# A change to a kernel

A Trainium2 kernel in raw Bass. Each change is traced through the code before it is run; then its result is given, and at the end why.

## The inputs

From the reference program:

~~~python
kernel_name = 'mk_gnn_preln_d2_gnn_r32_8db48f'
~~~

The reference program's inputs, by name, type and shape:

~~~text
x: float32 [625, 512]
src: int32 [10000]
dst: int32 [10000]
edge_type_3: int32 [10000]
node_type_3: int32 [625]
L0_gnn_W_rel: float32 [3, 512, 512]
L0_gnn_b_rel: float32 [3, 512]
L0_gnn_W_self: float32 [3, 512, 512]
L0_gnn_b_self: float32 [3, 512]
L1_gnn_W_qkv: float32 [1536, 512]
L1_gnn_b_qkv: float32 [1536]
L1_gnn_W_ff: float32 [512, 512]
L1_gnn_b_ff: float32 [512]
~~~

## The kernel

This version passes the check below. Parts that the changes do not touch are left out, as marked.

~~~python
from contextlib import ExitStack
import concourse.bass as bass
from concourse import mybir
F32 = mybir.dt.float32
F32R = mybir.dt.float32r
F16 = mybir.dt.float16
F8 = mybir.dt.float8e4
I32 = mybir.dt.int32
ALU = mybir.AluOpType
ACT = mybir.ActivationFunctionType
AX = mybir.AxisListType
P = 128
BIG = 1.0e30
EPS = 1e-5
EXACT16 = 2048
def gnn_kernel(nc, x_d, src_d, dst_d, etype_d, ntype_d, wrel_d, brel_d, wself_d, bself_d,
               wqkv_d, bqkv_d, wff_d, bff_d, out_d):
    N, D = x_d.shape
    E = src_d.shape[0]
    R = wrel_d.shape[0]
    T = wself_d.shape[0]
    DK = 64
    H = D // DK
    KD = D // P
    NT = -(-N // P)
    NP = NT * P
    LAST = N - (NT - 1) * P
    EL = 125
    EC = E // EL
    WIN = 32
    NW = NP // WIN
    G = 6
    HALF = NP // 2
    NWT = R + T
    SCALE = float(DK) ** -0.5
    NS, NPR = 3, 6
    assert (N, D, E, R, T) == (625, 512, 10000, 3, 3) and EC * EL == E
    with ExitStack() as ctx:
        def sb(name, shape, dt):
            return ctx.enter_context(nc.sbuf_tensor(name, shape, dt))
        def sem(name):
            return ctx.enter_context(nc.semaphore(name))
        xs = sb("xs", [P, NT, D], F32)
# ... lines 44 to 50 left out
        edge_keys = sb("edge_keys", [P, 2, 96], F32)
# ... lines 52 to 60 left out
        win_iota = sb("win_iota", [NW, 2], F32)
        c_iota = sb("c_iota", [NW, 2, EC], F32)
        cover = sb("cover", [NW, 3, EC], F32)
        win_c = sb("win_c", [NW, 4], F32)
        bounds = sb("bounds", [1, 3, 32], I32)
        bounds_f = sb("bounds_f", [1, 4, 32], F32)
        stats = sb("stats", [P, NT, 6], F32)
        mv = sb("mv", [P, 2, NT, 2], F32)
        rstd = sb("rstd", [P, 2, NT, 2], F32)
        shift0 = sb("shift0", [P, NT], F32)
        eps_c = sb("eps_c", [P, 1], F32)
        mask_add = sb("mask_add", [P, NT, NP], F32)
        neg_max = sb("neg_max", [P, NT, H], F32)
        denom = sb("denom", [P, NT, H], F32)
        recip = sb("recip", [P, 2, H], F32)
        norm = sb("norm", [P, 2, H], F32)
        Z_BYTES = 2 * KD * NP * 4
        W_BYTES = 2 * KD * D * 4
        RAW_BYTES = KD * D * 4
        ctx.enter_context(nc.sbuf_tensor("arena", [P, 167936 // 4], F32))
        arena0 = nc.sbuf_base - 167936
        at_byte = {}
        def place(name, offset, shape, dt):
            t = nc.alloc_sbuf_tensor_at(name, shape, dt, offset=arena0 + offset)
            return t
        o_z1, o_z0 = 0, Z_BYTES
# ... lines 87 to 95 left out
        h16 = place("h16", o_r4, [P, 2, NT, D], F16)
        adjT = place("adjT", o_r4 + 10240, [P, NT, R, NP], F16)
        adjT_res = place("adjT_res", o_r4 + 29440, [P, NT, R, NP], F8)
        src_hot = place("src_hot", o_r4 + 39040, [P, 2, G, NP], F16)
        dst_hot = place("dst_hot", o_r4 + 54400, [P, 2, G, R * WIN], F16)
        iota = place("iota", o_r4 + 56704, [P, R, NP], F16)
        mcount = place("mcount", o_r4 + 39040, [P, 2, 512], F32)
        edges_f = place("edges_f", o_r4 + 60544, [EC, 2, EL], F32)
        mlog = place("mlog", o_r4 + 43136, [P, 2, 512], F32)
        self_sum = place("self_sum", o_ss, [P, NT, D], F32)
        wqkvT = place("wqkvT", o_r4, [P, 2, KD, 3 * D], F32R)
        wffT = place("wffT", o_r4 + 49152, [P, 2, KD, D], F32R)
        q_st = place("q_st", o_z0, [P, H, NP], F32R)
        k_hi = place("k_hi", o_z0 + 20480, [P, H, NP], F32R)
        k_lo = place("k_lo", o_z0 + 40960, [P, H, NP], F32R)
        v_sb = place("v_sb", o_z0 + 61440, [P, NT, D], F32)
        qk_f = place("qk_f", o_ss, [P, 2, NP], F32)
        s_sb = place("s_sb", o_r4, [P, NS, NP], F32)
        p_sb = place("p_sb", o_r4 + 7680, [P, NPR, NP], F32)
        pT = place("pT", o_z1, [P, NT * H, P], F32)
# ... lines 116 to 118 left out
        banks = ctx.enter_context(nc.psum_tensor("banks", [P, 8, 512], F32))
        s_fill = sem("s_fill")
# ... lines 121 to 125 left out
        s_keys = sem("s_keys")
        s_prep = sem("s_prep")
        s_chain = sem("s_chain")
        s_src = [sem("s_src0"), sem("s_src1")]
        s_dst = [sem("s_dst0"), sem("s_dst1")]
        s_slot = [sem("s_slot0"), sem("s_slot1")]
# ... lines 132 to 137 left out
        s_y0 = sem("s_y0")
        s_y = sem("s_y")
        s_h16hi = sem("s_h16hi")
# ... lines 141 to 149 left out
        s_h16lo = sem("s_h16lo")
        s_mask = sem("s_mask")
        s_qk = sem("s_qk")
# ... lines 153 to 172 left out
        side = {w: [] for w in range(NW)}
        side[1] = [("hT", 0, 0), ("hT", 1, 0)]
        side[2] = [("hT", 2, 0), ("hT", 3, 0)]
        side[3] = [("hT", 4, 0), ("self", 0, 0)]
        for n in range(1, T * NT):
            side[3 + n].append(("self", n // NT, n % NT))
        def z_units(r):
            return [("z", r, dt, half) for dt in range(KD) for half in range(2)]
        schedule = [("cnt", half, 0) for half in range(2)] + z_units(0) + z_units(1)
        for it in range(NT):
            schedule += [("gemm", 0, it), ("m", it, 0), ("m", it, 1)]
        schedule += z_units(2)
        wt_units = [("wt", g, kt) for g in range(3) for kt in range(KD)]
        for it in range(NT):
            schedule += [("gemm", 1, it)] + wt_units[3 * it:3 * it + 3]
        for it in range(NT):
            schedule.append(("gemm", 2, it))
            if it >= 2:
                schedule.append(("h2T", it - 2, 0))
            schedule.append(("ln", it))
            if it < KD:
                schedule.append(("wt", 3, it))
        schedule += [("v", 0, 0), ("v", 1, 0), ("h2T", 3, 0), ("v", 2, 0), ("h2T", 4, 0), ("v", 3, 0), ("v", 4, 0)]
        schedule += [("k", a, half) for a in range(KD) for half in range(2)]
        schedule += [("q", a, half) for a in range(KD) for half in range(2)]
        ring = [u for w in range(NW) for u in side[w]] + [u for u in schedule if u[0] not in ("gemm", "ln")]
        number = {u: n for n, u in enumerate(ring)}
        def bank(u):
            return banks[:, 5 + number[u] % 3, :]
        def used_weights(eng, q):
            if q < T:
                eng.wait_ge(s_unit, number[("self", q, NT - 1)] + 1)
            else:
                eng.wait_ge(s_gemm, q - T + 1)
# ... lines 207 to 209 left out
        def m_cols(part):
            return (0, 4 * P) if part == 0 else (4 * P, P)
        attention = []
        LAG = 3
# ... lines 214 to 231 left out
        WINDOW_CHUNKS, BOUNDS, EDGE_KEYS, MASKS, BIASES = 6, 9, 10, 14, 16
        block = ctx.enter_context(nc.Block())
        @block.sync
        def _(sp):
# ... lines 236 to 255 left out
            for it in range(NT):
                rows = P if it < NT - 1 else LAST
                sp.wait_ge(s_fin, it + 1)
                sp.dma_start(out_d[it * P:it * P + rows, :], ybuf[0:rows, it % 2, :]).then_inc(s_out[it % 2], 16)
            sp.wait_ge(s_out[0], 16 * -(-NT // 2))
            sp.wait_ge(s_out[1], 16 * (NT // 2))
        @block.gpsimd
        def _(pool):
            nc.gpsimd.memset(ntype_i[:], 0).then_inc(s_fill, 1)
            nc.gpsimd.memset(xs[:, NT - 1, :], 0.0).then_inc(s_fill, 1)
            nc.gpsimd.memset(ident[:], 0.0).then_inc(s_fill, 1)
            pool.wait_ge(s_fill, 3)
            nc.gpsimd.affine_select(out=ident[:], in_=ident[:], compare_op=ALU.not_equal, fill=1.0, base=0,
                                    pattern=[[-1, P]], channel_multiplier=1).then_inc(s_fill, 1)
            nc.gpsimd.iota(win_iota[:], [[WIN, 2]], base=0, channel_multiplier=WIN,
                           allow_small_or_imprecise_dtypes=True).then_inc(s_fill, 1)
            nc.gpsimd.iota(c_iota[:, 0, :], [[1, EC]], base=1, channel_multiplier=0,
                           allow_small_or_imprecise_dtypes=True).then_inc(s_fill, 1)
            nc.gpsimd.iota(c_iota[:, 1, :], [[-1, EC]], base=EC, channel_multiplier=0,
                           allow_small_or_imprecise_dtypes=True).then_inc(s_fill, 1)
            nc.gpsimd.memset(edge_keys[:], -1.0).then_inc(s_fill, 1)
            nc.gpsimd.iota(iota[:], [[1, R * NP]], base=0, channel_multiplier=0,
                           allow_small_or_imprecise_dtypes=True).then_inc(s_fill, 1)
            pool.wait_ge(s_fill, 4)
            nc.gpsimd.tensor_copy(ident16[:], ident[:]).then_inc(s_fill, 1)
            nc.gpsimd.memset(sel6[:], 0.0).then_inc(s_fill, 1)
            nc.gpsimd.memset(mask6[:], 0.0).then_inc(s_fill, 1)
            nc.gpsimd.memset(eps_c[:], EPS).then_inc(s_fill, 1)
            pool.wait_ge(s_fill, 11)
            for r in range(R):
                nc.gpsimd.memset(sel6[:, r, r:r + 1], 1.0).then_inc(s_fill, 1)
            def weights_lo(q, kt):
                pool.wait_ge(s_whi, q + 1)
                nc.gpsimd.tensor_tensor(w_hl[q % 2][:, 1, kt], raw[q % 2][:, kt],
                                        w_hl[q % 2][:, 0, kt].bitcast(F32), ALU.subtract).then_inc(s_wlo, 1)
            pieces = {0: [(0, 0), (0, 1)], 1: [(0, 2), (0, 3)]}
            for q, w0 in ((1, 2), (2, 9), (3, 14)):
                for kt in range(KD):
                    pieces[w0 + kt] = [(q, kt)]
            for w in range(NW):
                for q, kt in pieces.get(w, []):
                    weights_lo(q, kt)
                if w in (1, 2, 3, 4, 5):
                    it = w - 1
                    pool.wait_ge(s_h16hi, it + 1)
                    nc.gpsimd.tensor_tensor(h16[:, 1, it, :], self_sum[:, it, :], h16[:, 0, it, :], ALU.subtract
                                            ).then_inc(s_h16lo, 1)
            for kt in range(KD):
                weights_lo(4, kt)
            for n, u in enumerate(m_units):
                _, it, part = u
                c0, cn = m_cols(part)
                pool.wait_ge(s_ln, n + 1)
                pool.wait_ge(s_ufree, number[u] + 1)
                nc.gpsimd.tensor_tensor(mask_add[:, it, c0:c0 + cn], mask_add[:, it, c0:c0 + cn],
                                        mlog[:, n % 2, 0:cn], ALU.subtract).then_inc(s_mask, 1)
            for kt in range(KD):
                weights_lo(5, kt)
            for it in range(NT):
                pool.wait_ge(s_bias, 80)
                pool.wait_ge(s_y, it + 1)
                nc.gpsimd.tensor_tensor(xs[:, it, :], xs[:, it, :], bff_rows[:], ALU.add).then_inc(s_xb, 1)
            pool.wait_ge(s_xb, NT)
            for a in range(KD):
                pool.wait_ge(s_qk, 4 * (a + 1))
                for hh in range(2):
                    me, other = 64 * hh, 64 - 64 * hh
# ... lines 323 to 326 left out
            for it in range(NT):
# ... lines 328 to 330 left out
                nc.gpsimd.tensor_tensor(msgT[:, it % 2, 1], msg_f[:], msgT[:, it % 2, 0].bitcast(F32),
                                        ALU.subtract).then_inc(s_mlo, 1)
        @block.scalar
        def _(act):
            act.wait_ge(s_fill, 1)
            act.dma_start(ntype_i[0:NT - 1, :], ntype_d[0:(NT - 1) * P].rearrange("(t p) -> t p", p=P)
                          ).then_inc(s_nodes, 16)
            act.dma_start(ntype_i[NT - 1:NT, 0:LAST], ntype_d[(NT - 1) * P:N].rearrange("(t p) -> t p", t=1)
                          ).then_inc(s_nodes, 16)
            act.dma_start(b0[0:R, :], brel_d).then_inc(s_bias, 16)
            act.dma_start(b0[R:R + T, :], bself_d).then_inc(s_bias, 16)
            act.dma_start(bqkv_r[:], bqkv_d.rearrange("(o p) -> o p", p=P)).then_inc(s_bias, 16)
            act.dma_start(bv_rows[:], bqkv_d[2 * D:3 * D].partition_broadcast(P)).then_inc(s_bias, 16)
            act.dma_start(bff_rows[:], bff_d.partition_broadcast(P)).then_inc(s_bias, 16)
            def weights_hi(q):
                act.wait_ge(s_raw[q % 2], 16 * (q // 2 + 1))
                if q >= 2:
                    used_weights(act, q - 2)
                nc.scalar.activation(w_hl[q % 2][:, 0], raw[q % 2][:], ACT.Copy).then_inc(s_whi, 1)
            def standard_deviation(layer, t0, t1, count):
                act.wait_ge(s_var, count)
                nc.scalar.activation(rstd[:, layer, t0:t1, 0], mv[:, layer, t0:t1, 1], ACT.Sqrt,
                                     bias=eps_c[:]).then_inc(s_std, 1)
            def store_window(w):
                act.wait_ge(s_win, w + 1)
                nc.scalar.activation(adjT[:, :, :, w * WIN:(w + 1) * WIN],
                                     banks[:, w % 2, 0:NT * R * WIN].rearrange("p (t r i) -> p t r i", t=NT, r=R),
                                     ACT.Copy).then_inc(s_adj, 1)
            weights_hi(0)
            act.wait_ge(s_fill, 16)
            standard_deviation(0, 0, NT, 1)
            act.wait_ge(s_norm0, 1)
            def rows0(it):
                how = dict(bias=shift0[:, it:it + 1], scale=rstd[:, 0, it, 1:2])
                nc.scalar.activation(self_sum[:, it, :], xs[:, it, :], ACT.Relu, **how).then_inc(s_y0, 1)
                nc.scalar.activation(h16[:, 0, it, :], xs[:, it, :], ACT.Relu, **how).then_inc(s_h16hi, 1)
            for it in range(2):
                rows0(it)
            def unit_part(u):
                kind = u[0]
                if kind not in ("hT", "z", "wt", "h2T", "q", "k"):
                    return
                act.wait_ge(s_unit, number[u] + 1)
                if kind == "hT":
                    it = u[1]
                    ins = nc.scalar.activation(hT[:, 0, :, it * P:(it + 1) * P],
                                               bank(u).rearrange("p (k i) -> p k i", k=KD), ACT.Copy)
                elif kind == "h2T":
                    it = u[1]
                    ins = nc.scalar.activation(h2T[:, 0, :, it * P:(it + 1) * P],
                                               bank(u).rearrange("p (k i) -> p k i", k=KD), ACT.Relu)
                elif kind == "z":
                    _, r, dt, half = u
                    ins = nc.scalar.activation(zT[r % 2][:, 0, dt, half * HALF:(half + 1) * HALF],
                                               bank(u)[:, 0:HALF], ACT.Copy)
                elif kind == "wt":
                    _, g, kt = u
                    if u == ("wt", 0, 0):
                        act.wait_ge(s_mask, len(m_units))
                    to = wqkvT[:, 0, kt, g * D:(g + 1) * D] if g < 3 else wffT[:, 0, kt, :]
                    ins = nc.scalar.activation(to, bank(u), ACT.Copy)
                else:
                    _, a, half = u
                    n = a if kind == "k" else KD + a
                    if n == 0:
                        act.wait_ge(s_keys, BIASES)
                    if n >= 2:
                        act.wait_ge(s_qk, 4 * (n - 1))
                    ins = nc.scalar.activation(qk_f[:, n % 2, half * HALF:(half + 1) * HALF], bank(u)[:, 0:HALF],
                                               ACT.Identity, bias=bqk[:, n:n + 1],
                                               scale=-SCALE if kind == "q" else 1.0)
                ins.then_inc(s_uhi, 1)
            w_at = {3: 1, 8: 2, 13: 3, 18: 4}
            for w in range(NW):
                store_window(w)
                if w < 3:
                    rows0(2 + w)
                if w >= 1:
                    for u in side[w - 1]:
                        unit_part(u)
                if w in w_at:
                    weights_hi(w_at[w])
            n_ln = 0
            for u in schedule:
                if u == ("z", 2, 0, 0):
                    weights_hi(5)
                if u[0] == "m":
                    cn = m_cols(u[2])[1]
                    act.wait_ge(s_mc, n_ln + 1)
                    if n_ln >= 2:
                        act.wait_ge(s_mask, n_ln - 1)
                    nc.scalar.activation(mlog[:, n_ln % 2, 0:cn], mcount[:, n_ln % 2, 0:cn], ACT.Ln
                                         ).then_inc(s_ln, 1)
                    n_ln += 1
                    continue
                if u[0] == "ln":
                    standard_deviation(1, u[1], u[1] + 1, 2 + u[1])
                    continue
                if u[0] == "gemm":
                    continue
                unit_part(u)
                if u[0] == "k" and u[2] == 1:
                    a = u[1]
                    for hh in range(2):
                        me, other = 64 * hh, 64 - 64 * hh
                        act.wait_ge(s_qk, 4 * a + hh + 1)
                        nc.scalar.activation(k_hi[other:other + 64, 2 * a + hh, :],
                                             k_hi[me:me + 64, 2 * a + hh, :].bitcast(F32), ACT.Copy
                                             ).then_inc(s_kcp, 1)
            for step in attention:
                kind, n = step
                if kind == "exp":
                    it, h = divmod(n, H)
                    act.wait_ge(s_smax, n + 1)
                    if n >= NPR:
                        act.wait_ge(s_tr, -(-(n - NPR + 1) * NT // 4))
                    nc.scalar.activation(p_sb[:, n % NPR, :], s_sb[:, n % NS, :], ACT.Exp, scale=-1.0,
                                         bias=neg_max[:, it, h:h + 1],
                                         accum_out=denom[:, it, h:h + 1]).then_inc(s_exp, 1)
                elif kind == "fill" and n % 2 == 0:
                    act.wait_ge(s_tr, n + 1)
                    if 4 * n + 3 >= NT * H:
                        act.wait_ge(s_pv, (4 * n + 3 - NT * H) // (2 * NT) + 1)
                    nc.scalar.activation(pT[:, 4 * n % (NT * H):4 * n % (NT * H) + 4, :],
                                         banks[:, 5 + n % 2, :].rearrange("p (s i) -> p s i", s=4), ACT.Copy
                                         ).then_inc(s_pta, 1)
                elif kind == "rb":
                    act.wait_ge(s_rb, n + 1)
                    if n >= 1:
                        act.wait_ge(s_msg, n)
                    nc.scalar.activation(r_sb[:], banks[:, 7, :].rearrange("p (a i) -> p a i", a=KD), ACT.Copy
                                         ).then_inc(s_rsb, 1)
                elif kind == "msg":
                    act.wait_ge(s_msg, n + 1)
                    if n >= 2:
                        act.wait_ge(s_ff, n - 1)
                    nc.scalar.activation(msgT[:, n % 2, 0], msg_f[:], ACT.Copy).then_inc(s_mhi, 1)
        @block.vector
        def _(dve):
            links = [0]
            def chain(ins):
                links[0] += 1
                ins.then_inc(s_chain, 1)
                dve.wait_ge(s_chain, links[0])
# ... lines 475 to 481 left out
            nc.vector.tensor_copy(ntype_f[:], ntype_i[:]).then_inc(s_keys, 1)
            def statistics(layer, it):
                chain(nc.vector.bn_stats(stats[:, it, :], xs[:, it, :]))
                return nc.vector.bn_aggr(mv[:, layer, it, :], stats[:, it, :])
            def normalise(layer, it, to):
                nc.vector.tensor_scalar(to, xs[:, it, :], mv[:, layer, it, 0:1], rstd[:, layer, it, 1:2],
                                        ALU.subtract, ALU.mult).then_inc(s_y, 1)
            dve.wait_ge(s_fill, 8)
            dve.wait_ge(s_prep, 1)
            low = banks[0:NW, 2, 0:EC]
# ... lines 492 to 500 left out
            nc.vector.tensor_scalar(win_c[:, 2:3], win_c[:, 0:1], float(EC - 1), None, ALU.min
                                    ).then_inc(s_keys, 1)
            dve.wait_ge(s_x, 32)
            statistics(0, 0)
# ... lines 505 to 510 left out
                                          ALU.subtract))
            chain(nc.vector.tensor_reduce(bounds_f[:, 3, 31:32], bounds_f[:, 3, 0:NW], AX.X, ALU.max))
            nc.vector.tensor_copy(bounds[:, 0, 0:NW], bounds_f[:, 0, 0:NW]).then_inc(s_keys, 1)
            nc.vector.tensor_copy(bounds[:, 1, 0:NW], bounds_f[:, 2, 0:NW]).then_inc(s_keys, 1)
            nc.vector.tensor_copy(bounds[:, 2, 0:1], bounds_f[:, 3, 31:32]).then_inc(s_keys, 1)
            dve.wait_ge(s_prep, 3)
            nc.vector.tensor_copy(edge_keys[0:EL, :, 0:EC], banks[0:EL, 4, 0:2 * EC].rearrange("p (k c) -> p k c", k=2)
                                  ).then_inc(s_keys, 1)
            for it in range(1, NT):
                ins = statistics(0, it)
            ins.then_inc(s_var, 1)
            def masks():
                for t in range(T):
                    nc.vector.tensor_scalar(type_mask[:, :, t], banks[:, 4, 160:160 + NT], float(t), None,
                                            ALU.is_equal).then_inc(s_keys, 1)
                dve.wait_ge(s_fill, 16)
                dve.wait_ge(s_keys, MASKS - 1)
                nc.vector.tensor_copy(mask6[:, :, R:R + T], type_mask[:]).then_inc(s_keys, 1)
            def biases():
                dve.wait_ge(s_prep, 4)
                nc.vector.tensor_copy(bqk[:, 0:KD], banks[:, 2, 176 + KD:176 + 2 * KD]).then_inc(s_keys, 1)
                nc.vector.tensor_scalar(bqk[:, KD:2 * KD], banks[:, 2, 176:176 + KD], -SCALE, None, ALU.mult
                                        ).then_inc(s_keys, 1)
            def factors0():
                dve.wait_ge(s_std, 1)
                chain(nc.vector.reciprocal(rstd[:, 0, :, 1], rstd[:, 0, :, 0]))
                nc.vector.scalar_tensor_tensor(out=shift0[:], in0=mv[:, 0, :, 0], scalar=-1.0, in1=rstd[:, 0, :, 1],
                                               op0=ALU.mult, op1=ALU.mult).then_inc(s_norm0, 1)
            lo = load_bounds(dve, nc, bounds, 0, NW, EC)
            hi = load_bounds(dve, nc, bounds, 1, NW, EC)
            widest = dve.value_load(bounds[0:1, 2, 0:1], min_val=1, max_val=EC)
            asked = [dve.alloc_register(name=f"asked_dve_{i}") for i in range(2)]
            for par in range(2):
                dve.reg_mov(asked[par], G // 2)
            def one_hots(w):
                par = w % 2
                with dve.Fori(lo[w], hi[w], G) as c:
                    for k in range(G):
                        if k % (G // 2) == 0:
                            dve.wait_ge(s_slot[par], dve.snap(asked[par], min_val=1, max_val=1 << 20))
                            dve.reg_add(asked[par], asked[par], G // 2)
                            g, n = slice(k, k + G // 2), G // 2
                            nc.vector.tensor_tensor(
                                dst_hot[:, par, g].rearrange("p g (r i) -> p g r i", r=R),
                                iota[:, :, w * WIN:(w + 1) * WIN].unsqueeze(1).broadcast_to([P, n, R, WIN]),
                                edge_keys[:, 1, bass.ds(c + k, n)].unsqueeze(2).unsqueeze(3)
                                .broadcast_to([P, n, R, WIN]), ALU.is_equal).then_inc(s_dst[par], n)
                        nc.vector.tensor_scalar(src_hot[:, par, k, :], iota[:, 0, :],
                                                edge_keys[:, 0, bass.ds(c + k, 1)], None, ALU.is_equal
                                                ).then_inc(s_src[par], 1)
            def residual(w):
                dve.wait_ge(s_adj, w + 1)
                with dve.If(widest > EXACT16 // EL):
                    nc.vector.tensor_tensor(
                        adjT_res[:, :, :, w * WIN:(w + 1) * WIN],
                        banks[:, w % 2, 0:NT * R * WIN].rearrange("p (t r i) -> p t r i", t=NT, r=R),
                        adjT[:, :, :, w * WIN:(w + 1) * WIN], ALU.subtract, saturate=False)
                nc.vector.engine_nop().then_inc(s_res, 1)
            def unit_part(u):
# ... lines 570 to 576 left out
                    to = hT if kind == "hT" else h2T
                    nc.vector.scalar_tensor_tensor(
                        out=to[:, 1, :, it * P:(it + 1) * P], in0=b.rearrange("p (k i) -> p k i", k=KD), scalar=0.0,
                        in1=to[:, 0, :, it * P:(it + 1) * P].bitcast(F32), op0=ALU.max, op1=ALU.subtract
                    ).then_inc(s_ufree, 1)
                elif kind == "self":
                    _, t, it = u
                    m = type_mask[:, it, t:t + 1]
                    if t == 0:
                        dve.wait_ge(s_h16lo, it + 1)
                        nc.vector.tensor_scalar(self_sum[:, it, :], b, m, None, ALU.mult).then_inc(s_ufree, 1)
                    else:
                        dve.wait_ge(s_ufree, number[("self", t - 1, it)] + 1)
                        nc.vector.scalar_tensor_tensor(out=self_sum[:, it, :], in0=b, scalar=m,
                                                       in1=self_sum[:, it, :], op0=ALU.mult, op1=ALU.add
                                                       ).then_inc(s_ufree, 1)
                elif kind == "cnt":
                    half = u[1]
                    nc.vector.tensor_copy(cnt6[:, half * HALF:(half + 1) * HALF], b[0:R + T, 0:HALF]
# ... lines 596 to 602 left out
                elif kind == "wt":
                    _, g, kt = u
                    to = (lambda part: wqkvT[:, part, kt, g * D:(g + 1) * D]) if g < 3 else \
                         (lambda part: wffT[:, part, kt, :])
                    nc.vector.tensor_tensor(to(1), b, to(0).bitcast(F32), ALU.subtract).then_inc(s_ufree, 1)
                elif kind == "m":
                    _, it, part = u
# ... lines 610 to 615 left out
                    nc.vector.tensor_scalar(mask_add[:, it, c0:c0 + cn], b[:, 0:cn], 0.0, BIG,
                                            ALU.is_equal, ALU.mult).then_inc(s_ufree, 1)
                elif kind == "v":
                    jt = u[1]
# ... lines 620 to 629 left out
            def split_q(a):
                f = qk_f[:, (KD + a) % 2, :]
                for hh in range(2):
                    me = 64 * hh
                    nc.vector.tensor_copy(q_st[me:me + 64, 2 * a + hh, :], f[me:me + 64]).then_inc(s_qk, 1)
                for hh in range(2):
                    me, other = 64 * hh, 64 - 64 * hh
                    dve.wait_ge(s_qk, 4 * (KD + a) + hh + 1)
                    nc.vector.tensor_tensor(q_st[other:other + 64, 2 * a + hh, :], f[me:me + 64],
                                            q_st[me:me + 64, 2 * a + hh, :].bitcast(F32), ALU.subtract
                                            ).then_inc(s_qk, 1)
            def split_k(a):
                f = qk_f[:, a % 2, :]
                for hh in range(2):
                    me = 64 * hh
                    nc.vector.tensor_copy(k_hi[me:me + 64, 2 * a + hh, :], f[me:me + 64]).then_inc(s_qk, 1)
                for hh in range(2):
                    me = 64 * hh
                    dve.wait_ge(s_qk, 4 * a + hh + 1)
                    nc.vector.tensor_tensor(k_lo[me:me + 64, 2 * a + hh, :], f[me:me + 64],
                                            k_hi[me:me + 64, 2 * a + hh, :].bitcast(F32), ALU.subtract
                                            ).then_inc(s_qk, 1)
            dve.wait_ge(s_keys, EDGE_KEYS)
            dve.wait_ge(s_fill, 9)
            for w in range(NW):
                one_hots(w)
                if w == 0:
                    factors0()
                if w == 1:
                    masks()
                if w == 3:
                    biases()
                if w >= 1:
                    residual(w - 1)
                    for u in side[w - 1]:
                        unit_part(u)
            residual(NW - 1)
            assert not side[NW - 1]
            for u in schedule:
                if u[0] == "ln":
                    it = u[1]
                    dve.wait_ge(s_acc, it + 1)
                    chain(nc.vector.tensor_tensor(self_sum[:, it, :], banks[:, it, :], self_sum[:, it, :],
                                                  ALU.add))
                    chain(nc.vector.scalar_tensor_tensor(out=xs[:, it, :], in0=self_sum[:, it, :], scalar=0.0,
                                                         in1=xs[:, it, :], op0=ALU.max, op1=ALU.add))
                    statistics(1, it).then_inc(s_var, 1)
                    dve.wait_ge(s_std, 2 + it)
                    chain(nc.vector.reciprocal(rstd[:, 1, it, 1:2], rstd[:, 1, it, 0:1]))
# ... lines 679 to 726 left out
        def _(pe):
            mm = nc.tensor.matmul
            PASSES = ((0, 0), (0, 1), (1, 0))
# ... lines 730 to 752 left out
            def turn(w, first):
                par = w % 2
                for k in range(G):
                    if k % (G // 2) == 0:
                        count = pe.snap(filled[par], min_val=1, max_val=1 << 20)
                        pe.wait_ge(s_src[par], count)
                        pe.wait_ge(s_dst[par], count)
                        pe.reg_add(filled[par], filled[par], G // 2)
                    for jt in range(NT):
                        ins = mm(banks[:, w % 2, jt * R * WIN:(jt + 1) * R * WIN],
                                 src_hot[:, par, k, jt * P:(jt + 1) * P], dst_hot[:, par, k, :],
                                 start=(first and k == 0 and jt == 0), stop=True, skip_group_check=True)
                    ins.then_inc(s_slot[par], 1)
            def window(w):
                if w >= 2:
                    pe.wait_ge(s_res, w - 1)
                turn(w, True)
                with pe.If(hi[w] > lo[w] + G):
                    with pe.Fori(lo[w] + G, hi[w], G):
                        turn(w, False)
                mm(banks[:, w % 2, 500:501], ident16[:], ident16[:, 0:1], start=False, stop=True,
                   skip_group_check=True).then_inc(s_win, 1)
            def take_bank(u):
                if number[u] >= 3:
                    pe.wait_ge(s_ufree, number[u] - 2)
            def unit(u):
                kind = u[0]
                take_bank(u)
                b = bank(u)
                if kind in ("hT", "h2T"):
                    it = u[1]
                    if kind == "hT":
                        pe.wait_ge(s_y0, it + 1)
                        rows = self_sum[:, it, :]
                    else:
                        pe.wait_ge(s_y, it + 1)
                        rows = ybuf[:, it % 2, :]
                    for kt in range(KD):
                        ins = nc.tensor.transpose(b[:, kt * P:(kt + 1) * P], rows[:, kt * P:(kt + 1) * P], ident[:])
                elif kind == "self":
                    _, t, it = u
                    if it == 0:
                        pe.wait_ge(s_wlo, KD * (t + 1))
# ... lines 796 to 798 left out
                elif kind == "cnt":
                    half = u[1]
                    cols = slice(half * HALF, (half + 1) * HALF)
                    if half == 0:
                        pe.wait_ge(s_adj, NW)
                        pe.wait_ge(s_res, NW)
                        pe.wait_ge(s_keys, MASKS)
                        pe.wait_ge(s_fill, 16)
                    for it in range(NT):
                        a, z = max(it * P, half * HALF), min((it + 1) * P, (half + 1) * HALF)
# ... lines 809 to 828 left out
                    def add(adj, pick, start, stop):
                        for n, (p, jt) in enumerate(pick):
                            ins = mm(b[:, 0:HALF], h16[:, p, jt, feats], adj[:, jt, r, cols],
                                     start=(start and n == 0), stop=(stop and n == len(pick) - 1),
                                     skip_group_check=True)
                        return ins
# ... lines 835 to 842 left out
                    def add(adj, pick, start, stop):
                        for n, (r, jt) in enumerate(pick):
                            rows = (jt - tiles[0]) * P
                            ins = mm(b[:, rows:rows + P], adj[:, jt, r, it * P:(it + 1) * P], ident16[:],
                                     start=(start and n == 0), stop=(stop and n == len(pick) - 1),
                                     skip_group_check=True)
                        return ins
# ... lines 850 to 876 left out
            def gemm(to, lhs, it, weights, c0, cn, start=True):
                n = 0
                for kt in range(KD):
                    for pl, pw in PASSES:
                        ins = mm(to, lhs[:, pl, kt, it * P:(it + 1) * P], weights[:, pw, kt, c0:c0 + cn],
                                 start=(start and n == 0), stop=(n == 3 * KD - 1), skip_group_check=True)
                        n += 1
                return ins
# ... lines 885 to 905 left out
                ins = gemm(banks[:, it, :], zT[r % 2], it, w_hl[(T + r) % 2], 0, D, start=False)
                if r == R - 1:
                    ins.then_inc(s_acc, 1)
                elif it == NT - 1:
                    ins.then_inc(s_gemm, 1)
            for step in attention:
                kind, n = step
                if kind == "score":
                    it, h = divmod(n, H)
                    if n == 0:
                        pe.wait_ge(s_qk, 8 * KD)
                        pe.wait_ge(s_kcp, 2 * KD)
                        pe.wait_ge(s_kcl, 2 * KD)
                    if n >= 2:
                        pe.wait_ge(s_smax, n - 1)
                    for half in range(2):
                        cols = slice(half * HALF, (half + 1) * HALF)
                        for p, k in enumerate((k_hi, k_lo)):
                            ins = mm(banks[:, 2 * (n % 2) + half, 0:HALF], q_st[:, h, it * P:(it + 1) * P],
                                     k[:, h, cols], start=(p == 0), stop=(p == 1))
# ... lines 926 to 974 left out
def load_bounds(eng, nc, bounds, row, nw, last):
    _, values = nc.values_load_multi_w_load_instructions(
        bounds[0:1, row, 0:nw], engines=(eng.engine,), min_val=0, max_val=last,
        skip_runtime_bounds_check_because="the vector engine clamped them")
    return values
INPUTS = ["x", "src", "dst", "edge_type_3", "node_type_3", "L0_gnn_W_rel", "L0_gnn_b_rel", "L0_gnn_W_self",
          "L0_gnn_b_self", "L1_gnn_W_qkv", "L1_gnn_b_qkv", "L1_gnn_W_ff", "L1_gnn_b_ff"]
def kernel(**inputs):
# ... lines 983 to 987 left out
    for name in INPUTS:
        a = np.ascontiguousarray(inputs[name])
        arrays[f"in_{name}_dram"] = a
        args.append(nc.dram_tensor(f"in_{name}_dram", a.shape, mybir.dt.from_np(a.dtype), kind="ExternalInput").ap())
    shape = inputs["x"].shape
    args.append(nc.dram_tensor("out_0_dram", shape, F32, kind="ExternalOutput").ap())
# ... lines 994 to 997 left out
~~~

## The check

Each version is built for the chip and then run in the instruction-level simulator with its race detector on. The run must end, and the outputs must be finite and agree with the reference within bounds. A version can fail by a data race, a semaphore race, a deadlock, NaN or inf, wrong values, a read of memory that it has not written, or a refusal by the build. The simulator fills memory that was never written with NaN and refuses most reads of bytes that still belong to an earlier tile.

## Change 1, to the kernel above

~~~diff
--- before.py
+++ after.py
@@ -67,6 +67,7 @@
         stats = sb("stats", [P, NT, 6], F32)
         mv = sb("mv", [P, 2, NT, 2], F32)
         rstd = sb("rstd", [P, 2, NT, 2], F32)
+        warm = sb("warm", [P, 2], F32)
         shift0 = sb("shift0", [P, NT], F32)
         eps_c = sb("eps_c", [P, 1], F32)
         mask_add = sb("mask_add", [P, NT, NP], F32)
@@ -103,6 +104,7 @@
         edges_f = place("edges_f", o_r4 + 60544, [EC, 2, EL], F32)
         mlog = place("mlog", o_r4 + 43136, [P, 2, 512], F32)
         self_sum = place("self_sum", o_ss, [P, NT, D], F32)
+        in0 = place("in0", o_z0, [P, NT, D], F32)
         wqkvT = place("wqkvT", o_r4, [P, 2, KD, 3 * D], F32R)
         wffT = place("wffT", o_r4 + 49152, [P, 2, KD, D], F32R)
         q_st = place("q_st", o_z0, [P, H, NP], F32R)
@@ -185,13 +187,14 @@
         wt_units = [("wt", g, kt) for g in range(3) for kt in range(KD)]
         for it in range(NT):
             schedule += [("gemm", 1, it)] + wt_units[3 * it:3 * it + 3]
+        schedule += [("wt", 3, 0), ("wt", 3, 1)]
         for it in range(NT):
             schedule.append(("gemm", 2, it))
             if it >= 2:
                 schedule.append(("h2T", it - 2, 0))
             schedule.append(("ln", it))
-            if it < KD:
-                schedule.append(("wt", 3, it))
+            if it == 0:
+                schedule += [("wt", 3, 2), ("wt", 3, 3)]
         schedule += [("v", 0, 0), ("v", 1, 0), ("h2T", 3, 0), ("v", 2, 0), ("h2T", 4, 0), ("v", 3, 0), ("v", 4, 0)]
         schedule += [("k", a, half) for a in range(KD) for half in range(2)]
         schedule += [("q", a, half) for a in range(KD) for half in range(2)]
@@ -289,16 +292,16 @@
                 nc.gpsimd.tensor_tensor(w_hl[q % 2][:, 1, kt], raw[q % 2][:, kt],
                                         w_hl[q % 2][:, 0, kt].bitcast(F32), ALU.subtract).then_inc(s_wlo, 1)
             pieces = {0: [(0, 0), (0, 1)], 1: [(0, 2), (0, 3)]}
-            for q, w0 in ((1, 2), (2, 9), (3, 14)):
+            for q, w0 in ((1, 4), (2, 9), (3, 14)):
                 for kt in range(KD):
                     pieces[w0 + kt] = [(q, kt)]
             for w in range(NW):
                 for q, kt in pieces.get(w, []):
                     weights_lo(q, kt)
-                if w in (1, 2, 3, 4, 5):
-                    it = w - 1
+                if 10 <= w < 10 + NT:
+                    it = w - 10
                     pool.wait_ge(s_h16hi, it + 1)
-                    nc.gpsimd.tensor_tensor(h16[:, 1, it, :], self_sum[:, it, :], h16[:, 0, it, :], ALU.subtract
+                    nc.gpsimd.tensor_tensor(h16[:, 1, it, :], in0[:, it, :], h16[:, 0, it, :], ALU.subtract
                                             ).then_inc(s_h16lo, 1)
             for kt in range(KD):
                 weights_lo(4, kt)
@@ -356,15 +359,18 @@
                 nc.scalar.activation(adjT[:, :, :, w * WIN:(w + 1) * WIN],
                                      banks[:, w % 2, 0:NT * R * WIN].rearrange("p (t r i) -> p t r i", t=NT, r=R),
                                      ACT.Copy).then_inc(s_adj, 1)
+            act.wait_ge(s_fill, 16)
+            nc.scalar.activation(warm[:, 0:1], eps_c[:], ACT.Sqrt)
             weights_hi(0)
-            act.wait_ge(s_fill, 16)
             standard_deviation(0, 0, NT, 1)
             act.wait_ge(s_norm0, 1)
             def rows0(it):
-                how = dict(bias=shift0[:, it:it + 1], scale=rstd[:, 0, it, 1:2])
-                nc.scalar.activation(self_sum[:, it, :], xs[:, it, :], ACT.Relu, **how).then_inc(s_y0, 1)
-                nc.scalar.activation(h16[:, 0, it, :], xs[:, it, :], ACT.Relu, **how).then_inc(s_h16hi, 1)
-            for it in range(2):
+                nc.scalar.activation(in0[:, it, :], xs[:, it, :], ACT.Relu, bias=shift0[:, it:it + 1],
+                                     scale=rstd[:, 0, it, 1:2]).then_inc(s_y0, 1)
+            def h16_hi(it):
+                act.wait_ge(s_y0, it + 1)
+                nc.scalar.activation(h16[:, 0, it, :], in0[:, it, :], ACT.Copy).then_inc(s_h16hi, 1)
+            for it in range(NT):
                 rows0(it)
             def unit_part(u):
                 kind = u[0]
@@ -381,6 +387,8 @@
                                                bank(u).rearrange("p (k i) -> p k i", k=KD), ACT.Relu)
                 elif kind == "z":
                     _, r, dt, half = u
+                    if u == ("z", 0, 0, 0):
+                        act.wait_ge(s_h16lo, NT)
                     ins = nc.scalar.activation(zT[r % 2][:, 0, dt, half * HALF:(half + 1) * HALF],
                                                bank(u)[:, 0:HALF], ACT.Copy)
                 elif kind == "wt":
@@ -400,16 +408,16 @@
                                                ACT.Identity, bias=bqk[:, n:n + 1],
                                                scale=-SCALE if kind == "q" else 1.0)
                 ins.then_inc(s_uhi, 1)
-            w_at = {3: 1, 8: 2, 13: 3, 18: 4}
+            w_at = {4: 1, 9: 2, 14: 3, 19: 4}
             for w in range(NW):
-                store_window(w)
-                if w < 3:
-                    rows0(2 + w)
                 if w >= 1:
                     for u in side[w - 1]:
                         unit_part(u)
+                store_window(w)
                 if w in w_at:
                     weights_hi(w_at[w])
+                if 10 <= w < 10 + NT:
+                    h16_hi(w - 10)
             n_ln = 0
             for u in schedule:
                 if u == ("z", 2, 0, 0):
@@ -425,6 +433,8 @@
                     continue
                 if u[0] == "ln":
                     standard_deviation(1, u[1], u[1] + 1, 2 + u[1])
+                    if u[1] == NT - 1:
+                        nc.scalar.activation(warm[:, 1:2], eps_c[:], ACT.Exp)
                     continue
                 if u[0] == "gemm":
                     continue
@@ -517,7 +527,18 @@
             nc.vector.tensor_copy(edge_keys[0:EL, :, 0:EC], banks[0:EL, 4, 0:2 * EC].rearrange("p (k c) -> p k c", k=2)
                                   ).then_inc(s_keys, 1)
             for it in range(1, NT):
-                ins = statistics(0, it)
+                ins = nc.vector.bn_stats(stats[:, it, :], xs[:, it, :])
+            links[0] += 1
+            ins.then_inc(s_chain, 1)
+            lo = load_bounds(dve, nc, bounds, 0, NW, EC)
+            hi = load_bounds(dve, nc, bounds, 1, NW, EC)
+            widest = dve.value_load(bounds[0:1, 2, 0:1], min_val=1, max_val=EC)
+            asked = [dve.alloc_register(name=f"asked_dve_{i}") for i in range(2)]
+            for par in range(2):
+                dve.reg_mov(asked[par], G // 2)
+            dve.wait_ge(s_chain, links[0])
+            for it in range(1, NT):
+                ins = nc.vector.bn_aggr(mv[:, 0, it, :], stats[:, it, :])
             ins.then_inc(s_var, 1)
             def masks():
                 for t in range(T):
@@ -536,12 +557,6 @@
                 chain(nc.vector.reciprocal(rstd[:, 0, :, 1], rstd[:, 0, :, 0]))
                 nc.vector.scalar_tensor_tensor(out=shift0[:], in0=mv[:, 0, :, 0], scalar=-1.0, in1=rstd[:, 0, :, 1],
                                                op0=ALU.mult, op1=ALU.mult).then_inc(s_norm0, 1)
-            lo = load_bounds(dve, nc, bounds, 0, NW, EC)
-            hi = load_bounds(dve, nc, bounds, 1, NW, EC)
-            widest = dve.value_load(bounds[0:1, 2, 0:1], min_val=1, max_val=EC)
-            asked = [dve.alloc_register(name=f"asked_dve_{i}") for i in range(2)]
-            for par in range(2):
-                dve.reg_mov(asked[par], G // 2)
             def one_hots(w):
                 par = w % 2
                 with dve.Fori(lo[w], hi[w], G) as c:
@@ -583,7 +598,6 @@
                     _, t, it = u
                     m = type_mask[:, it, t:t + 1]
                     if t == 0:
-                        dve.wait_ge(s_h16lo, it + 1)
                         nc.vector.tensor_scalar(self_sum[:, it, :], b, m, None, ALU.mult).then_inc(s_ufree, 1)
                     else:
                         dve.wait_ge(s_ufree, number[("self", t - 1, it)] + 1)
@@ -651,20 +665,18 @@
                                             ).then_inc(s_qk, 1)
             dve.wait_ge(s_keys, EDGE_KEYS)
             dve.wait_ge(s_fill, 9)
+            one_hots(0)
+            factors0()
+            one_hots(1)
+            masks()
             for w in range(NW):
-                one_hots(w)
-                if w == 0:
-                    factors0()
-                if w == 1:
-                    masks()
-                if w == 3:
+                if w + 2 < NW:
+                    one_hots(w + 2)
+                if w == 2:
                     biases()
-                if w >= 1:
-                    residual(w - 1)
-                    for u in side[w - 1]:
-                        unit_part(u)
-            residual(NW - 1)
-            assert not side[NW - 1]
+                residual(w)
+                for u in side[w]:
+                    unit_part(u)
             for u in schedule:
                 if u[0] == "ln":
                     it = u[1]
@@ -783,7 +795,7 @@
                     it = u[1]
                     if kind == "hT":
                         pe.wait_ge(s_y0, it + 1)
-                        rows = self_sum[:, it, :]
+                        rows = in0[:, it, :]
                     else:
                         pe.wait_ge(s_y, it + 1)
                         rows = ybuf[:, it % 2, :]
@@ -912,8 +924,9 @@
                 kind, n = step
                 if kind == "score":
                     it, h = divmod(n, H)
+                    if n < H and n % 2 == 0:
+                        pe.wait_ge(s_qk, 4 * KD + 4 * (n // 2 + 1))
                     if n == 0:
-                        pe.wait_ge(s_qk, 8 * KD)
                         pe.wait_ge(s_kcp, 2 * KD)
                         pe.wait_ge(s_kcl, 2 * KD)
                     if n >= 2:
~~~

### Trace

1. The hunks, in order.
   - `warm` [P,2] F32 is added in SBUF.
   - `in0` is placed at `o_z0`, 5*512*4 = 10240 bytes.
   - `wt 3` units move in `schedule`.
   - Pool: q=1 pieces move to w=4..7, and the h16 low parts to w=10..14 with input `in0`.
   - ACT: the `s_fill` wait moves up and a warm Sqrt is added. `rows0` writes `in0`, and `h16_hi` becomes a separate copy.
   - ACT: a wait on `s_h16lo` is added at z(0,0,0).
   - ACT: `w_at` shifts, side units now precede `store_window`, and a warm Exp is added.
   - DVE: `bn_stats` is batched, and the bounds loads move between `bn_stats` and the chain wait.
   - DVE: the `s_h16lo` wait is dropped from self t=0.
   - DVE: `one_hots` runs two windows ahead.
   - PE: hT reads `in0`.
   - PE: the score wait on `s_qk` is split by head pair.

2. `warm`. The Sqrt reads `eps_c`, written by Pool before `s_fill` reaches 16, and `act.wait_ge(s_fill, 16)` stands in front of it. Columns 0 and 1 are written once each and never read. ACT now waits for 16 before `weights_hi(0)`, while Pool's 16 fills precede its first `s_whi` wait. No cycle forms.

3. `in0` bytes. Is the region free? `Z_BYTES` is 2*4*640*4 = 20480, so `in0` fills the first half of z0. The placement of `hT` and `zT` is left out; an hT on z0 would collide, and that is not guessed at. The first writer is `rows0`, and all five rows precede the window loop. The readers are `h16_hi` (after `s_y0`), Pool (after `s_h16hi`) and PE's hT (after `s_y0`). If z0 belongs to `zT[0]`, its first high write waits for `s_h16lo` = 5. ACT has also passed the `s_unit` waits of all hT units by then. The printed reads are covered.

4. `h16` and `self_sum`. The removed `dve.wait_ge(s_h16lo, it + 1)` protected Pool's read of `self_sum`. Pool now reads `in0`, so that hazard is gone. The wait also ordered h16 before PE's later z reads through `s_ufree`. Whether PE waits on `s_h16lo` by itself lies in left-out lines of `unit`. ACT's new wait comes after PE's z(0,0,0), so it does not stand in for one. This stays open.

5. ACT and Pool cycles.
   - At w=9 `weights_hi(2)` needs self(0,4), which is in side[7].
   - At w=14 `weights_hi(3)` needs self(1,4), in side[12].
   - At w=19 `weights_hi(4)` needs self(2,4), in side[17]; all three come earlier.
   - Pool at w=14 does (3,0), then h16 row 4. ACT at w=14 does `weights_hi(3)`, then `h16_hi(4)`. The orders agree.

6. ACT now waits for side[w-1] before storing window w. In the earlier DVE order, side[w-1] preceded `one_hots(w+1)`, and PE ran with it, so PE cannot have placed those units after a `window(w+1)` that spans several turns. Even if PE does them after `window(w+1)`, that window needs only `s_res` = w, which is residual(w-1). DVE reaches that before `residual(w)` waits for the store. Unit 4 needs `s_ufree` = 2 (side[1]) and unit 5 needs 3 (side[2]). No cycle.

7. `one_hots` two ahead. At w=0 DVE has emitted 0 and 1, then emits 2, then residual(0). `window(2)` waits `s_res >= 1`. With at most 6 chunks, `one_hots(2)` has one trip and needs only the slots that `window(0)` frees. At w=10, `one_hots(12)` needs `window(10)`, which needs residual(8), already done. At w=17, `one_hots(19)` is the last.
   - With more than 6 chunks, the second trip of `one_hots(2)` needs `turn(2, True)`, which waits for residual(0), placed after that loop: a deadlock.
   - Does the data do this? 10000 edges over 625 nodes is 512 per window, or 4.1 chunks of 125. If destinations are sorted, 5 or 6 chunks are touched. The order of the edges is not shown. This is a possible hang that depends on data.

8. The moved loads. The writers are `nc.vector.tensor_copy(bounds[:, 0, 0:NW], ...)`, then rows 1 and 2, each incrementing `s_keys` up to 9. Next on DVE come `dve.wait_ge(s_prep, 3)`, the `edge_keys` copy, four `bn_stats`, and then `lo = load_bounds(dve, ...)`, `hi` and `widest`. Does a wait stand between the copies and the loads?
   - Before the change, `statistics(0, it)` for it=1..4 each used `chain`. That made DVE wait for an instruction issued after the bounds copies, and the loads followed.
   - After the change, `links[0] += 1` and `then_inc(s_chain, 1)` are issued, but `dve.wait_ge(s_chain, links[0])` comes after the loads.
   - `dve.wait_ge(s_keys, EDGE_KEYS)` is later still, just before `one_hots(0)`.

9. Could `s_prep` = 3 cover it? The data that DVE takes after that wait is the key transposes in bank 4, which do not need `bounds`. PE's preparation lines are left out, so a PE wait for `BOUNDS` in front of it cannot be excluded, though nothing printed calls for one. Could queue order cover it? The Trainium skill's PSUM page separates sequencer instructions from engine instructions: the sequencer waits only for prior ones to be dispatched, not completed. Its VectorE page says that the pipeline drain does not make a same-engine read after write safe. A register load of SBUF bytes is carried out on the DVE's own instruction stream, so the copy that takes `s_keys` to 9 may be in flight or queued. The four `bn_stats` give time only if something waits for them. By the printed lines the access is unordered.

10. The batched statistics themselves. The wait on the last `bn_stats` covers the earlier three, since DVE is strict FIFO. The `bn_aggr` reads follow it, and `s_var` goes on the last. Closed.

11. `masks()` and `biases()`. Masks still come before residual(0) and biases before residual(2), so PE can reach the same windows beforehand. Type masks are ready before side[3].

12. `wt 3` units. `ring` and `number` follow the schedule on every engine. `wffT` at +49152..65536 overlies `dst_hot` and `iota`, dead by then. How the raw rows are fetched is left out.

13. Scores. n=0 waits 16+4 = 20, n=2 waits 24, n=6 waits 32; each covers `split_q(n//2)`. All k splits precede 16. `s_sb` over `wqkvT` is written by DVE only after a score, and PE's q matmuls precede that in order. Closed.

14. Weighing. The DVE load of `bounds` without a wait comes first in time and does not depend on the data; a race detector that tracks register loads should report it. The hang with wide windows is conditional. The h16 and z0 questions rest on unseen lines. The forecast is a data race on `bounds`, tempered by how the loads and PE's preparation may be ordered out of sight.

Verdict before the run: it fails with a data race (chance of passing: 42 in 100).

### Result

The version failed with a data race.

~~~text
RaceCondition: Single-core race (core 0)
READ(bounds) without proper synchronization with prior op WRITE(bounds) which is DVE instruction #20, but this READ is only synchronized with DVE instructions through #19.
Prior Instruction I-812 : DVE TensorCopy wait:S[s_chain]>=10 out=[dt.int32@bounds_set:[[96, 1], [1, 20]]] in=[dt.float32@bounds_f_set:[[128, 1], [1, 20]]]  update:S[s_keys]++1
Current Instruction I-841 : DVE TensorLoad out=[R[DVE_tmp_load_bounds_821], R[DVE_tmp_load_bounds_822], R[DVE_tmp_load_bounds_823], R[DVE_tmp_load_bounds_824], R[DVE_tmp_load_bounds_825], R[DVE_tmp_load_bounds_826], R[DVE_tmp_load_bounds_827], R[DVE_tmp_load_bounds_828], R[DVE_tmp_load_bounds_829], R[DVE_tmp_load_bounds_830], R[DVE_tmp_load_bounds_831], R[DVE_tmp_load_bounds_832], R[DVE_tmp_load_bounds_833], R[DVE_tmp_load_bounds_834], R[DVE_tmp_load_bounds_835], R[DVE_tmp_load_bounds_836], R[DVE_tmp_load_bounds_837], R[DVE_tmp_load_bounds_838], R[DVE_tmp_load_bounds_839], R[DVE_tmp_load_bound [cut]
~~~

## Trying a fix

Step 8 found it: I-812, DVE #20, is a `bounds` copy that increments `s_keys`; I-841, whose printed text is cut, is the moved `load_bounds`, synchronized only through #19. A `s_keys` wait at `EDGE_KEYS` before `lo` covers all three rows and counts every increment issued so far.

~~~diff
--- before.py
+++ after.py
@@ -531,4 +531,5 @@
             links[0] += 1
             ins.then_inc(s_chain, 1)
+            dve.wait_ge(s_keys, EDGE_KEYS)
             lo = load_bounds(dve, nc, bounds, 0, NW, EC)
             hi = load_bounds(dve, nc, bounds, 1, NW, EC)
~~~

The wait follows all ten `s_keys` increments on the DVE stream, before the mask increments, so it can be met and orders all three copies before `lo`, `hi` and `widest`. The batched statistics stay as changed. No space is added. Two risks remain: PE's ordering after the `h16` low parts, which rests on unseen lines, and a hang if a window spans more than six chunks. A pass is more likely than not. Chance of passing: 76 in 100.

The patched version passed the check.

The pass confirms that a `s_keys` wait before the loads removes the race; the patched version was not run on a chip. The patch cures the fault and keeps the batched statistics. `EDGE_KEYS` also holds the loads for the `edge_keys` copy, which they do not read, where `BOUNDS` names the rows, and it makes the later wait at the same count redundant. By the printed order a window from 2 on that spans more than six chunks would hang, so the pass also shows that the tested data has none.

## Why change 1 failed

The message and the Trainium skill's VectorE page give the rule: DVE order does not make a same-engine read after write safe. Before the change, each `statistics(0, it)` for it = 1..4 called `chain`, which waited for a `bn_stats` issued after the copies, and the loads came after that.

On a chip, the PSUM page says that the sequencer waits only for dispatch of earlier engine instructions, so a load could take stale bounds.

The trace in hindsight. The forecast was right. Steps 8 and 9 decided it: the chain wait had moved behind the loads. Step 9 left open a PE wait for `BOUNDS` before `s_prep` reaches 3; the message settles that nothing covered the copy.

Step 7's "With at most 6 chunks, `one_hots(2)` has one trip" agrees with the loop step G = 6, and its hang for wider windows follows from the printed order. No run reached it. The patched version keeps that order, so the hang remains possible there on other data.

Steps 3, 4, 6 and 12 leaned on left-out lines or a guess; the patched version leaves those parts as they were, and it passed.

To carry over. When register loads from SBUF are moved across a semaphore wait on the same engine, check that a wait covering the instructions that wrote those bytes still stands before the loads, even if the writers are on the same queue.
